# A change to a kernel

A Trainium2 kernel in Tile for eight cores. Each change is traced through the code before it is run; then its result is given, and at the end why.

## The inputs

From the reference program:

~~~python
kernel_name = 'mk_decoder_postln_d1_seqx_r2_634e94'
~~~

The reference program's inputs, by name, type and shape, before any split over the cores:

~~~text
x: bfloat16 [2, 2048, 512]
ctx_1024: bfloat16 [2, 77, 512]
L0_attn_qkv_w: bfloat16 [512, 1536]
L0_attn_qkv_b: bfloat16 [1536]
L0_attn_proj_w: bfloat16 [512, 512]
L0_attn_proj_b: bfloat16 [512]
L0_xattn_Wq: bfloat16 [512, 512]
L0_xattn_Wk: bfloat16 [512, 512]
L0_xattn_Wv: bfloat16 [512, 512]
L0_xattn_Wo: bfloat16 [512, 512]
L0_xattn_bo: bfloat16 [512]
L0_xattn_gx: bfloat16 [512]
L0_xattn_bx: bfloat16 [512]
L0_xattn_gl: bfloat16 [512]
L0_xattn_bl: bfloat16 [512]
L0_ffn_router_w: bfloat16 [8, 512]
L0_ffn_w1: bfloat16 [8, 512, 2048]
L0_ffn_b1: bfloat16 [8, 2048]
L0_ffn_w2: bfloat16 [8, 2048, 512]
L0_ffn_b2: bfloat16 [8, 512]
~~~

## The kernel

This version passes the check below. Parts that the changes do not touch are left out, as marked.

~~~python
import numpy as np
import ml_dtypes
import concourse.bass as bass
import concourse.mybir as mybir
from concourse.kernels.custom_comms.mesh import tile_mesh_allgather_device, tile_mesh_alltoall_device
F32, BF, F16, I32 = mybir.dt.float32, mybir.dt.bfloat16, mybir.dt.float16, mybir.dt.int32
ACT = mybir.ActivationFunctionType
OP = mybir.AluOpType
AX = mybir.AxisListType
SYNC = mybir.DependencyInfo(mybir.DependencyClass.Sync, mybir.DependencyReason.DATA)
GROUPS = [list(range(8))]
ALL = ("core_a", "core_b", "hbm")
EPS = 1e-5
SHIFT = 45.0
W = 516
CAP = 768
NB = CAP // 128
CAPA = 384
NA = CAPA // 128
NK = 3
def input_shard_spec():
    return {
        "x": ("core_a", None, None),
        "ctx_1024": ("core_a", None, None),
        "L0_ffn_w1": (ALL, None, None),
        "L0_ffn_b1": (ALL, None),
        "L0_ffn_w2": (ALL, None, None),
        "L0_ffn_b2": (ALL, None),
    }
def kernel(tc, ins, outs):
    nc = tc.nc
    V, S, G, T = nc.vector, nc.scalar, nc.gpsimd, nc.tensor
# ... lines 33 to 37 left out
    def const(arr, name):
        return nc.inline_tensor(arr, name=name)
    eye = np.eye(128)
    c_idb = const(eye.astype(ml_dtypes.bfloat16), "c_idb")
# ... lines 42 to 53 left out
    c_cf = const(cfa, "c_cf")
    from contextlib import ExitStack
    with ExitStack() as es:
        P1 = es.enter_context(tc.sbuf_pool(name="p1", bufs=1))
        P2 = es.enter_context(tc.sbuf_pool(name="p2", bufs=2))
        PP = es.enter_context(tc.psum_pool(name="pp", bufs=1))
        ppool = ExitStack()
        PS = ppool.enter_context(tc.psum_pool(name="ps", bufs=1))
        DR = es.enter_context(tc.tile_pool(name="dr", bufs=1, space=bass.MemoryType.DRAM))
        xpool = ExitStack()
        PX = xpool.enter_context(tc.sbuf_pool(name="px", bufs=1))
        def ps_m(shape, dt=F32):
            return PP.tile(shape, dt, tag="m", bufs=2, name="ps_m")
        xin = []
        xsh = ins["x"][:, :, :].rearrange("o (q t p) d -> q p (o t) d", q=4, p=128)
        for q in range(4):
            xin.append(PX.tile([128, 4, 512], BF, tag=f"xin{q}", bufs=1, name=f"xin{q}"))
        nc.sync.dma_start(xin[0][:], xsh[0])
        idb = P1.tile([128, 128], BF, name="idb")
        nc.scalar.dma_start(idb[:], c_idb[:, :])
        wqkv = PX.tile([128, 3, 4, 128], BF, name="wqkv")
# ... lines 75 to 77 left out
        vq = PX.tile([2, 128], BF, name="vq")
# ... lines 79 to 81 left out
        cf = P1.tile([128, 11], F32, name="cf")
        nc.scalar.dma_start(cf[:], c_cf[bass.ds(pid, 1), :, :].rearrange("o p c -> (o p) c"))
        eid, io8 = cf[:, 0:1], cf[:, 1:9]
        vr = PX.tile([68, 128], BF, name="vr")
# ... lines 86 to 90 left out
        ones = P1.tile([128, 128], BF, name="ones")
        V.memset(ones[:], 1.0)
        wide = P1.tile([128, 512], BF, name="wide")
        V.memset(wide[:], 0.0)
        idh = P1.tile([128, 128], F16, name="idh")
        V.tensor_copy(idh[:], idb[:])
        bqk32 = P1.tile([128, 2], F32, name="bqk32")
        lnp = P1.tile([128, 4, 4], F32, name="lnp")
        b1 = P1.tile([128, 16], F32, name="b1")
        bvT = PX.tile([128, 4], BF, name="bvT")
        bpr = PX.tile([1, 512], BF, name="bpr")
        rw = P1.tile([128, 4, 8], BF, name="rw")
        def qk_bias():
            pt = ps_m([128, 2], BF)
            T.transpose(pt[:], vq[:], idb[0:2, 0:2])
            V.tensor_copy(bqk32[:], pt[:])
        def small_vectors():
            pt = ps_m([128, 68], BF)
            T.transpose(pt[:], vr[:], idb[0:68, 0:68])
            V.tensor_copy(lnp[:].rearrange("p a b -> p (a b)"), pt[:, 0:16])
            V.tensor_copy(b1[:], pt[:, 16:32])
            V.tensor_copy(bvT[:], pt[:, 64:68])
            V.tensor_copy(rw[:], pt[:, 32:64].rearrange("p (e k) -> p k e", k=4))
        xown = P1.tile([128, 4, 512], BF, name="xown")
        nc.sync.dma_start(xown[:], ins["x"][:, :, :].rearrange("o (q g p) d -> g p (o q) d", q=4, g=4)[bass.ds(g, 1)].rearrange("o p q d -> (o p) q d"))
        wp = P1.tile([128, 4, 512], BF, name="wp")
        nc.sync.dma_start(wp[:], ins["L0_attn_proj_w"][:, :].rearrange("(k p) n -> p k n", p=128))
        def row(name, key, n=512):
            t = P1.tile([1, n], BF, name=name)
            nc.sync.dma_start(t[:], ins[key][:].rearrange("(o n) -> o n", o=1))
            return t
        bp = row("bp", "L0_attn_proj_b")
        bo = row("bo", "L0_xattn_bo")
        b2 = P1.tile([1, 512], BF, name="b2")
        nc.sync.dma_start(b2[:], ins["L0_ffn_b2"][:, :])
        ctx = P1.tile([77, 512], BF, name="ctx")
        nc.sync.dma_start(ctx[:], ins["ctx_1024"][:, :, :].rearrange("o m d -> (o m) d"))
        def kmat(name, key):
            t = (PX if name in ("wk", "wv") else P1).tile([128, 4, 512], BF, name=name)
            nc.sync.dma_start(t[:], ins[key][:, :].rearrange("(k p) n -> p k n", p=128))
            return t
        wk, wv = kmat("wk", "L0_xattn_Wk"), kmat("wv", "L0_xattn_Wv")
        wq, wo = kmat("wq", "L0_xattn_Wq"), kmat("wo", "L0_xattn_Wo")
        cb = P1.tile([128, 3, 128], BF, name="cb")
# ... lines 135 to 137 left out
        w1 = P1.tile([128, 4, 2048], BF, name="w1")
        w2 = P1.tile([128, 16, 512], BF, name="w2")
        def newton_rsqrt(vv, n, tag):
            p = vv.shape[0]
            y = P2.tile([p, n], F32, name="nt_y" + tag)
            t = P2.tile([p, n], F32, name="nt_t" + tag)
            V.tensor_scalar(y[:].bitcast(I32), vv.bitcast(I32), -0.5, 1597463007.0, op0=OP.mult, op1=OP.add)
            for _ in range(3):
                V.tensor_tensor(t[:], y[:], y[:], op=OP.mult)
                V.scalar_tensor_tensor(t[:], t[:], -0.5, vv, op0=OP.mult, op1=OP.mult)
                V.scalar_tensor_tensor(y[:], t[:], 1.5, y[:], op0=OP.add, op1=OP.mult)
            return y
        def stats(src, p, tag):
            st = P2.tile([p, 6], F32, name="st" + tag)
            mv = P2.tile([p, 2], F32, name="mv" + tag)
            V.bn_stats(st[:], src)
            V.bn_aggr(mv[:], st[:])
            return mv
        euler = P1.tile([128, 8], F32, name="euler")
        V.memset(euler[:], float(np.e))
        mhalf = P1.tile([128, 2], F32, name="mhalf")
        V.memset(mhalf[:], -0.5)
        def rs_pair(mv, p, tag):
            vv = P2.tile([p, 2], F32, name="vv" + tag)
            rs = P2.tile([p, 2], F32, name="rs" + tag)
            V.tensor_scalar(vv[:, 0:1], mv[:, 1:2], 1.0, EPS, op0=OP.mult, op1=OP.add)
            V.tensor_scalar(vv[:, 1:2], mv[:, 1:2], 1.0 + EPS, EPS * EPS, op0=OP.mult, op1=OP.add)
            G.tensor_tensor(rs[:], vv[:], mhalf[0:p], op=OP.pow)
            return rs
        qTs = [[P1.tile([128, 512], F16, name=f"qT{i}_{j}") for j in range(2)] for i in range(4)]
        kTs = [P1.tile([128, 512], F16, name=f"kT{i}") for i in range(4)]
        vs = [P1.tile([128, 4, 128], BF, name=f"v{i}") for i in range(4)]
        xTs = [PX.tile([128, 4, 512], BF, name=f"xT{i}") for i in range(4)]
        def proj_q(i):
            p = ps_m([128, 512])
            for k in range(4):
                T.matmul(p[:], wqkv[:, 0, k], xTs[i][:, k], start=(k == 0), stop=(k == 3))
            for j in range(2):
                V.tensor_scalar(qTs[i][j][:], p[:], bqk32[:, 0:1], cf[:, 9 + j : 10 + j], op0=OP.add, op1=OP.mult)
        def proj_k(i):
            p = ps_m([128, 512])
            for k in range(4):
                T.matmul(p[:], wqkv[:, 1, k], xTs[i][:, k], start=(k == 0), stop=(k == 3))
            V.tensor_scalar(kTs[i][:], p[:], bqk32[:, 1:2], None, op0=OP.add)
        def x_transpose(i, t2):
            pt = ps_m([128, 4, 256], BF)
            for t in range(2):
                for k in range(4):
                    T.transpose(pt[:, k, t * 128 : (t + 1) * 128], xin[i][:, t2 * 2 + t, k * 128 : (k + 1) * 128], idb[:])
            V.tensor_copy(xTs[i][:, :, t2 * 256 : (t2 + 1) * 256], pt[:])
        def proj_v(i):
            p = ps_m([128, 4, 128])
            for t in range(4):
                for k in range(4):
                    T.matmul(p[:, t], xTs[i][:, k, t * 128 : (t + 1) * 128], wqkv[:, 2, k], start=(k == 0), stop=(k == 3))
            V.tensor_copy(vs[i][:], p[:])
        def qkv(i):
            x_transpose(i, 0)
            yield 1
            x_transpose(i, 1)
            yield 1
            proj_k(i)
            yield 1
            proj_v(i)
            yield 1
        def later_q(lo, hi):
            for i in range(lo, hi):
                proj_q(i)
                yield 1
        class Fill:
            def __init__(self):
                self.q, self.now, self.due, self.pe, self.scale = [], 0, None, True, 1
            def add(self, gen, delay=0, pe=True):
                self.q.append((self.now + delay, pe, gen))
            def step(self, pe=True):
                self.now += 1
                ran = False
                while self.q:
                    start, first_pe, gen = self.q[0]
                    if self.due is None:
                        due, need = start, first_pe
                    else:
                        due, need = self.due, self.pe
                    if self.now < due or (need and not pe):
                        break
                    ran = True
                    try:
                        v = next(gen)
                        v = v if isinstance(v, int) else v[0]
                        self.due, self.pe = self.now + abs(v) * self.scale, v > 0
                    except StopIteration:
                        self.q.pop(0)
                        self.due = None
                return ran
            def drain(self):
                while self.q:
                    self.step()
        fill, fill2 = Fill(), Fill()
        scores, probs, acc = {}, {}, {}
        chk = P1.tile([128, 96], F32, name="chk")
        def warm(n):
            w = PS.tile([128, 512], F32, tag="s", bufs=2, name="warm")
            for _ in range(n):
                T.matmul(w[:], ones[:], wide[:], start=True, stop=True)
        negmax, sel4 = {}, []
        def row_max(r):
            if not sel4:
                t = PX.tile([8, 8, 128], BF, name="sel4")
                V.tensor_copy(t[:], idb[0:8, 0:8].unsqueeze(2).broadcast_to([8, 8, 128]))
                sel4.append(t)
            nmx = PX.tile([128, 4, 4], BF, name="nmx")
            for qt in range(4):
                for hp in range(2):
                    for h in range(2):
                        r0 = h * 64
                        m2 = P2.tile([128, 2], F32, name="m2")
                        for half in range(2):
                            s = PS.tile([128, 2, 512], F32, tag="s", bufs=2, name="s")
                            for j in range(2):
                                T.matmul(s[:, j], qTs[r][hp][r0 : r0 + 64, qt * 128 : qt * 128 + 128], kTs[half * 2 + j][r0 : r0 + 64, :], start=True, stop=True)
                            V.tensor_reduce(m2[:, half : half + 1], s[:].rearrange("p a b -> p (a b)"), op=OP.max, axis=AX.X)
                        m1 = P2.tile([128, 1], F32, name="m1")
                        V.tensor_reduce(m1[:], m2[:], op=OP.max, axis=AX.X)
                        V.tensor_scalar(nmx[:, qt, hp * 2 + h : hp * 2 + h + 1], m1[:], -1.0, None, op0=OP.mult)
            pt = ps_m([4, 512], BF)
            for qt in range(4):
                T.transpose(pt[:, qt * 128 : qt * 128 + 128], nmx[:, qt], idb[:])
            nmT = PX.tile([4, 512], BF, name="nmT", bufs=2)
            V.tensor_copy(nmT[:], pt[:])
            negmax[r] = nmT
        def s_mm(r, kc, hp):
            s = PS.tile([128, 2, 512], F32, tag="s", bufs=2, name="s")
            kb, kk = kc // 4, (kc % 4) * 128
            for h in range(2):
                r0 = h * 64
                T.matmul(s[:, h], kTs[kb][r0 : r0 + 64, kk : kk + 128], qTs[r][hp][r0 : r0 + 64, :], start=True, stop=r not in negmax)
                if r in negmax:
                    T.matmul(s[:, h], sel4[0][0:4, hp * 2 + h], negmax[r][:], start=False, stop=True)
            scores[r, kc, hp] = s
        def s_exp(r, kc, hp):
            pt = PX.tile([128, 2, 512], BF, name="pt", bufs=6)
            S.activation(pt[:], scores.pop((r, kc, hp))[:], ACT.Exp, bias=0.0 if r in negmax else -SHIFT, scale=float(32 ** -0.5))
            probs[r, kc, hp] = pt
        def av_mm(r, kc, quiet=False):
            if kc == 0:
                acc[r] = (PP.tile([128, 512], F32, name="o"), PP.tile([128, 512], F32, name="sm"))
            o, sm = acc[r]
            pts = [probs.pop((r, kc, hp)) for hp in range(2)]
            for w in range(2):
                for h in range(4):
                    r0 = h * 32
                    lhs = vs[kc // 4][:, kc % 4, r0 : r0 + 32] if w == 0 else ones[:, 0:32]
                    T.matmul((o if w == 0 else sm)[r0 : r0 + 32, :], lhs, pts[h % 2][:, h // 2], start=(kc == 0), stop=(kc == 15), tile_position=(0, r0))
            if quiet and 0 < kc < 15:
                T.matmul(sm[0:32, 0:256], wide[:, 0:32], pts[0][:, 0, 0:256], start=False, stop=False, tile_position=(0, 0))
        def finish(r):
            o, sm = acc.pop(r)
            if r < 3:
                ob = PX.tile([128, 512], F32, name="ob")
                V.tensor_copy(ob[:], o[:])
            else:
                ob = o
            tr = PX.tile([128, 512], F32, name="tr")
# ... lines 301 to 303 left out
            rx = PX.tile([128, 512], F32, name="rx")
            V.tensor_copy(rx[:].rearrange("p (j i) -> p j i", i=32), rq.unsqueeze(2).broadcast_to([128, 16, 32]))
            rc = PX.tile([128, 512], F32, name="rc")
            V.transpose(rc[:], rx[:])
            snd = P2.tile([128, 2, 4, 128], BF, name="snd")
            V.tensor_tensor(snd[:, 0].rearrange("p a b -> p (a b)"), ob[:], rc[:], op=OP.mult)
            V.tensor_copy(snd[:, 1], snd[:, 0])
            return snd[:].rearrange("p b q t -> p (b q) t")
        def attention(on_round):
            seq = [(r, kc) for r in range(4) for kc in range(16)]
            s_mm(0, 0, 0)
            s_mm(0, 0, 1)
            proj_v(0)
            ran = True
            for i, (r, kc) in enumerate(seq):
                for hp in range(2):
                    s_exp(r, kc, hp)
                    if hp == 0 and i > 0:
                        av_mm(*seq[i - 1], quiet=not ran)
                        ran = False
                        if kc == 0:
                            on_round(r - 1, finish(r - 1))
                    ran |= fill.step(pe=hp == 0 or i > 13)
                    ran |= fill2.step()
                    if i + 1 < len(seq):
                        s_mm(*seq[i + 1], hp)
            av_mm(3, 15)
            while fill2.q:
                fill2.step()
        KT = P1.tile([128, 4, 77], BF, name="KT")
        Vc = P1.tile([77, 8, 65], BF, name="Vc")
        wqs = P1.tile([128, 4, 512], BF, name="wqs")
        xpb = P1.tile([128, 4, 512], F32, name="xpb")
        bob = P1.tile([128, 512], F32, name="bob")
        bqc = P1.tile([128, 4], F32, name="bqc")
        def setup():
            small_vectors()
            mv = stats(ctx[:], 77, "c")
            vv = P2.tile([77, 1], F32, name="vvc")
            V.tensor_scalar(vv[:], mv[:, 1:2], 1.0, EPS, op0=OP.mult, op1=OP.add)
            rsc = P2.tile([77, 1], F32, name="rsc")
            G.tensor_tensor(rsc[:], vv[:], mhalf[0:77, 0:1], op=OP.pow)
            blb = PX.tile([128, 4], BF, name="blb")
# ... lines 347 to 350 left out
            cn = PX.tile([77, 512], BF, name="cn")
# ... lines 352 to 356 left out
            cT = PX.tile([128, 4, 77], BF, name="cT")
# ... lines 358 to 376 left out
            p = ps_m([128, 512])
            T.matmul(p[:], ones[0:1, :], bpr[:], start=True, stop=True)
            for r in range(4):
                V.tensor_tensor(xpb[:, r], p[:], xown[:, r], op=OP.add)
            p = ps_m([128, 512])
            T.matmul(p[:], ones[0:1, :], bo[:], start=True, stop=True)
            V.tensor_copy(bob[:], p[:])
            yield 2
# ... lines 385 to 390 left out
        evs = P1.tile([128, 4, 8], F32, name="evs")
        agx = DR.tile([4, 8, 128, W], F16, name="agx")
        agf = DR.tile([4, 8, 128, 512], BF, name="agf")
        fins = [P1.tile([128, 512], BF, name=f"fin{r}") for r in range(4)]
        def phase2(r, rcv, safe=False):
            rsel = P2.tile([128, 4, 128], BF, name="rsel")
# ... lines 397 to 403 left out
            res = P2.tile([128, 512], F32, name="res", bufs=1)
# ... lines 405 to 407 left out
            z = P2.tile([128, 512], BF, name="z", bufs=1)
            V.tensor_scalar(z[:], res[:], mv[:, 0:1], rs[:, 1:2], op0=OP.subtract, op1=OP.mult)
            x1 = P2.tile([128, 512], F32, name="x1", bufs=1)
# ... lines 411 to 416 left out
            lT = P2.tile([128, 4, 128], BF, name="lT", bufs=1)
# ... lines 418 to 425 left out
            QT = P2.tile([128, 4, 128], BF, name="QT", bufs=1)
# ... lines 427 to 429 left out
            if r == 3 and not safe:
                ready = P2.tile([1, 1], F32, name="exp_ready")
                S.activation(ready[:], mhalf[0:1, 0:1], ACT.Exp)
            pe = P2.tile([77, 2, 4, 128], BF, name="pe", bufs=1)
            sx = [ps_m([77, 4, 128]) for _ in range(2)]
            if safe:
                xmT = []
                for par in range(2):
                    sq = PS.tile([128, 4, 77], F32, tag="s", bufs=2, name="sq")
                    for m in range(4):
                        T.matmul(sq[:, m], QT[64 * par : 64 * par + 64, m], KT[64 * par : 64 * par + 64, m], start=True, stop=True)
                    mq = P2.tile([128, 4], F32, name="mq")
                    V.tensor_reduce(mq[:], sq[:], op=OP.max, axis=AX.X)
                    mn = P2.tile([128, 4], BF, name="mn")
                    V.tensor_scalar(mn[:], mq[:], -1.0, None, op0=OP.mult)
                    st = PS.tile([4, 128], BF, tag="s", bufs=2, name="sqt")
                    T.transpose(st[:], mn[:], idb[:])
                    t = PX.tile([4, 128], BF, name="xmT", bufs=2)
                    V.tensor_copy(t[:], st[:])
                    xmT.append(t)
            for m in range(4):
                for par in range(2):
                    T.matmul(sx[par][:, m], KT[64 * par : 64 * par + 64, m], QT[64 * par : 64 * par + 64, m], start=True, stop=not safe)
                    if safe:
                        T.matmul(sx[par][:, m], sel4[0][0:4, m, 0:77], xmT[par][:], start=False, stop=True)
            yield -1, 0, 0.55
            for par in range(2):
                S.activation(pe[:, par], sx[par][:], ACT.Exp, scale=0.125)
            yield 3, 1.3, 0
            an = P2.tile([128, 4, 2, 64], BF, name="an", bufs=1)
            for par in range(2):
                pa = ps_m([128, 4, 65])
                for m in range(4):
                    T.matmul(pa[:, m], pe[:, par, m], Vc[:, 2 * m + par], start=True, stop=True)
                rx8 = chk[:, 64 + r * 8 + par * 4 : 68 + r * 8 + par * 4]
                V.reciprocal(rx8, pa[:, :, 64])
# ... lines 466 to 470 left out
            aT = P2.tile([128, 4, 128], BF, name="aT", bufs=1)
# ... lines 472 to 478 left out
            res2 = P2.tile([128, 512], F32, name="res2", bufs=1)
# ... lines 480 to 482 left out
            xx = P2.tile([128, W], F16, name="xx")
# ... lines 484 to 490 left out
            xr = P2.tile([128, 4, 128], F16, name="xr", bufs=1)
# ... lines 492 to 496 left out
            nm = P2.tile([128, 1], F32, name="nm")
            V.tensor_reduce(nm[:], lg[:], op=OP.max, axis=AX.X)
            nn = P2.tile([128, 1], F32, name="nn")
            V.tensor_scalar(nn[:], nm[:], -1.0, None, op0=OP.mult)
            eq = P2.tile([128, 8], F32, name="eq")
            V.tensor_scalar(eq[:], lg[:], nm[:], None, op0=OP.is_ge)
            V.tensor_tensor(eq[:], eq[:], io8, op=OP.mult)
            ev = P2.tile([128, 1], F32, name="ev")
# ... lines 505 to 508 left out
            el = P2.tile([128, 8], F32, name="el")
            se = P2.tile([128, 1], F32, name="se")
            if r > 1 and not safe:
                V.tensor_scalar(el[:], lg[:], nn[:], None, op0=OP.add)
                ex = P2.tile([128, 8], F32, name="ex")
                G.tensor_tensor(ex[:], euler[:], el[:], op=OP.pow)
                V.tensor_reduce(se[:], ex[:], op=OP.add, axis=AX.X)
            else:
                S.activation(el[:], lg[:], ACT.Exp, bias=nn[:], accum_out=se[:])
            V.reciprocal(se[:], se[:])
            V.tensor_copy(xx[:, 512:513], se[:])
            V.memset(xx[:, 513:W], 0.0)
            tile_mesh_allgather_device(tc, agx[r], xx[:], "R p f -> S R p f", replica_groups=GROUPS, stream="x")
            if r == 1 and not safe:
                fill2.add(route_a(), 4)
                fill2.add(early_slots(), 26)
        onesf = P1.tile([128, 32], F32, name="onesf")
        V.memset(onesf[:], 1.0)
        agrows = agx[:].rearrange("r R p w -> (r R p) w")
        doneA = P1.tile([128, 32], BF, name="doneA")
        V.memset(doneA[:], 0.0)
        blocks = {}
        def flat(ap):
            return ap.rearrange("p (b r g) -> p r b g", b=2, r=4)
        def natural(ap, r=4):
            return ap.rearrange("p (r b g) -> p r b g", r=r, b=2)
        def rank(mk, n, pos, base, tag, pool):
            pp = ps_m([128, 2, n])
            T.matmul(pp[:, 0], tri, mk, start=True, stop=True)
            T.matmul(pp[:, 1], ones[:], mk, start=True, stop=True)
            tot = pool.tile([128, n + 1], F32, name="tot" + tag)
            if base is None:
                V.memset(tot[:, 0:1], -1.0)
                base = -1.0
            else:
                V.tensor_copy(tot[:, 0:1], base)
            V.tensor_tensor_scan(tot[:, 1 : n + 1], onesf[:, 0:n], pp[:, 1], base, op0=OP.mult, op1=OP.add)
            V.tensor_tensor(pos, pp[:, 0], tot[:, 0:n], op=OP.add)
            return tot[:, n : n + 1]
        def split(pos, n, tag, pool):
            posi = pool.tile([128, 2, n], I32, name="posi" + tag)
            V.tensor_copy(posi[:, 0], pos)
            V.tensor_scalar(posi[:, 1], posi[:, 0], 127, None, op0=OP.bitwise_and)
            lob = pool.tile([128, n], BF, name="lob" + tag)
            V.tensor_copy(lob[:], posi[:, 1])
            hi = pool.tile([128, n], F32, name="hi" + tag)
            V.tensor_tensor(hi[:], pos, lob[:], op=OP.subtract)
            return lob, hi
        def one_hot(oh, lob):
            n = lob.shape[1]
            V.tensor_tensor(oh, io.unsqueeze(1).broadcast_to([128, n, 128]), lob.unsqueeze(2).broadcast_to([128, n, 128]), op=OP.is_equal)
        def tables(rhs, hi, mk, c0, hs):
            n = mk.shape[1]
            for i, h in enumerate(hs):
                V.scalar_tensor_tensor(rhs[:, :, 3, i], hi, 128.0 * h, mk, op0=OP.is_equal, op1=OP.mult)
            for c in range(3):
                V.tensor_tensor(rhs[:, :, c], rhs[:, :, 3], tabP[:, c, c0 : c0 + n].unsqueeze(2).broadcast_to([128, n, len(hs)]), op=OP.mult)
        def indices(oh, rhs, nb, names, tag, pool, extra=0, kept=None, counts=None):
            nt = rhs.shape[2]
# ... lines 568 to 571 left out
            ixf = pool.tile([128, nt, nb], F32, name="ixf" + tag)
            V.tensor_copy(ixf[:].rearrange("p c h -> p (c h)"), ip[:])
            gii = P1.tile([128, nb], I32, name="gii" + tag)
            V.scalar_tensor_tensor(gii[:], ixf[:, 0], 128.0, ixf[:, 1], op0=OP.mult, op1=OP.add)
            for b, nm in enumerate(names):
                xg = (P1 if tag == "a" else pool).tile([128, W], F16, name="xg" + nm)
                G.indirect_dma_start(xg[:], None, agrows, bass.IndirectOffsetOnAxis(gii[:, b : b + 1], 0))
                blocks[nm] = dict(xg=xg, b=b, kept=None if kept is None else ixf[:, 4, b : b + 1])
            oi = pool.tile([128, nb], F32, name="oi" + tag)
            V.scalar_tensor_tensor(oi[:], ixf[:, 2], 128.0, ixf[:, 1], op0=OP.mult, op1=OP.add)
            ep = pool.tile([128, nb], F32, name="ep" + tag)
            V.tensor_scalar(ep[:], ixf[:, 3], -8192.0, 8192.0, op0=OP.mult, op1=OP.add)
            oii = pool.tile([128, nb + extra], I32, name="oii" + tag)
# ... lines 585 to 588 left out
            oall = P1.tile([128, 8, nb + extra], I32, name="oall" + tag)
            tile_mesh_allgather_device(tc, oall[:], oii[:], "R p f -> S p R f", replica_groups=GROUPS, stream="e")
            for nm in names:
                blocks[nm]["oall"] = oall
            return oall
        def route_a():
            mk = PX.tile([128, 16], BF, name="mka")
            V.tensor_scalar(mk[:], evs[:, 0:2].rearrange("p r R -> p (r R)"), eid, None, op0=OP.is_equal)
            yield 1
            pos = PX.tile([128, 16], F32, name="posa")
# ... lines 599 to 602 left out
            rhs = PX.tile([128, 16, 4, NA], BF, name="rhsa")
            tables(rhs, hi[:], mk[:], 0, range(NA))
            oh = PX.tile([128, 16, 128], BF, tag="xin0", bufs=1, name="oha")
# ... lines 606 to 608 left out
            yield 2
            indices(oh, rhs, NA, [f"A{b}" for b in range(NA)], "a", PX)
            yield 1
        cnt = P1.tile([128, NK], F32, name="cnt")
        nk = P1.tile([128, 32], F32, name="nk")
        def route_b(pool):
            mk = pool.tile([128, 32], BF, name="mkb")
            V.tensor_scalar(mk[:, 0:24], evs[:, 0:3].rearrange("p r R -> p (r R)"), eid, None, op0=OP.is_equal)
            V.tensor_tensor(mk[:, 0:24], mk[:, 0:24], doneA[:, 0:24], op=OP.subtract)
            yield 1, 2.5, 0
            pos = pool.tile([128, 32], F32, name="posb")
            end = rank(mk[:, 0:24], 24, pos[:, 0:24], None, "e", pool)
            base = pool.tile([128, 1], F32, name="base")
            V.tensor_scalar(base[:], end, 255.0, None, op0=OP.max)
            lob, hi = split(pos[:, 0:24], 24, "e", pool)
            rhs = pool.tile([128, 24, 4, 2], BF, name="rhse")
            tables(rhs, hi[:], mk[:, 0:24], 0, (0, 1))
            oh = pool.tile([128, 32, 128], BF, name="ohb")
            for b0 in range(0, 24, 4):
                yield 1, 0, 0
                one_hot(oh[:, b0 : b0 + 4], lob[:, b0 : b0 + 4])
            yield 1, 0, 0
            indices(oh[:, 0:24], rhs, 2, ["E0", "E1"], "e", pool)
            yield 1, 0, 0.8
            mT = pool.tile([128, 4, 256], F16, name="mT2")
            for j in range(2):
                to_slots(blocks[f"E{j}"]["xg"], mT, j)
            mTs["E0"] = mT
            yield 1, 0, 0.6
            rhl = pool.tile([128, 32, 5, 2], BF, name="rhsl")
            tables(rhl[:, 0:24], hi[:], mk[:, 0:24], 0, (2, 3))
            t2 = pool.tile([128, 96], F32, name="t2")
            V.tensor_scalar(t2[:], chk[:], 1e-30, None, op0=OP.is_ge)
            yield "late"
            m2 = pool.tile([128, 32], BF, name="m2")
            V.tensor_scalar(mk[:, 24:32], evs[:, 3], eid, None, op0=OP.is_equal)
            V.tensor_scalar(flat(m2[:]), evs[:].rearrange("p r (b g) -> p r b g", b=2), eid, None, op0=OP.is_equal)
            yield 1, 0.4, 0
            rank(mk[:, 24:32], 8, pos[:, 24:32], base[:], "l", pool)
            lobl, hil = split(pos[:, 24:32], 8, "l", pool)
            posf = pool.tile([128, 32], F32, name="posf")
            rank(m2[:], 32, posf[:], None, "f", pool)
            one_hot(oh[:, 24:32], lobl[:])
            kept = pool.tile([128, 32], BF, name="kept")
            V.tensor_scalar(natural(kept[:]), flat(posf[:]), float(CAP), None, op0=OP.is_lt)
            tables(rhl[:, 24:32], hil[:], mk[:, 24:32], 24, (2, 3))
            V.tensor_tensor(rhl[:, :, 4], rhl[:, :, 3], kept[:].unsqueeze(2).broadcast_to([128, 32, 2]), op=OP.mult)
            def counts():
                V.scalar_tensor_tensor(t2[:], chk[:], 1e26, t2[:], op0=OP.is_le, op1=OP.mult)
                V.tensor_reduce(cnt[:, 0:1], t2[:], op=OP.add, axis=AX.X)
                V.tensor_scalar(nk[:], evs[:].rearrange("p r R -> p (r R)"), eid, None, op0=OP.is_equal)
                V.scalar_tensor_tensor(nk[:], kept[:], 0.0, nk[:], op0=OP.is_equal, op1=OP.mult)
                t1 = pool.tile([128, 32], F32, name="t1b")
                V.tensor_reduce(t1[:], rhl[:, :, 3], op=OP.add, axis=AX.X)
                V.tensor_tensor(t1[:], nk[:], t1[:], op=OP.is_gt)
                V.tensor_reduce(cnt[:, 1:2], t1[:], op=OP.add, axis=AX.X)
                t3 = pool.tile([128, 32], F32, name="t3b")
                V.tensor_tensor(t3[:], kept[:], mk[:], op=OP.mult)
                V.scalar_tensor_tensor(t3[:], pos[:], 512.0, t3[:], op0=OP.is_ge, op1=OP.mult)
                V.tensor_reduce(cnt[:, 2:3], t3[:], op=OP.add, axis=AX.X)
            yield 1, 3.6, 0.2
            late["oall"] = indices(oh, rhl, 2, ["L0", "L1"], "l", pool, NK, True, counts)
            yield 1, 4.0, 2.0
            for j in range(2):
                mT = pool.tile([128, 4, 128], F16, name=f"mTl{j}")
                to_slots(blocks[f"L{j}"]["xg"], mT, 0)
                mTs[f"L{j}"] = mT
            yield 1, 0, 0.6
        def route_all(pool):
            m2 = pool.tile([128, 32], BF, name="m2r")
            mk = pool.tile([128, 32], BF, name="mkr")
            V.tensor_scalar(mk[:], evs[:].rearrange("p r R -> p (r R)"), eid, None, op0=OP.is_equal)
            V.tensor_copy(flat(m2[:]), natural(mk[:]))
            posf = pool.tile([128, 32], F32, name="posfr")
            rank(m2[:], 32, posf[:], None, "r", pool)
            pos = pool.tile([128, 32], F32, name="posr")
            V.tensor_copy(natural(pos[:]), flat(posf[:]))
            lob, hi = split(pos[:], 32, "r", pool)
            rhs = pool.tile([128, 32, 4, NB], BF, name="rhsr")
            tables(rhs, hi[:], mk[:], 0, range(NB))
            oh = pool.tile([128, 32, 128], BF, name="ohr")
            one_hot(oh[:], lob[:])
            indices(oh, rhs, NB, [f"R{b}" for b in range(NB)], "r", pool)
        late = {}
        def to_slots(xg, mT, j):
            pt = ps_m([128, 4, 128], F16)
            for k in range(4):
                T.transpose(pt[:, k], xg[:, k * 128 : (k + 1) * 128], idh[:])
            V.tensor_copy(mT[:, :, j * 128 : (j + 1) * 128], pt[:])
        def ffn_in(mT, hT, n):
            cut = 4 if n < 256 else 2
            for f in range(16):
                ph = PS.tile([128, 512], F32, tag="s", bufs=4, name="ph")
                for k in range(4):
                    T.matmul(ph[:, 0:n], w1[:, k, f * 128 : (f + 1) * 128], mT[:, k], start=(k == 0), stop=(k == 3))
                    if k % cut == cut - 1 and k < 3:
                        yield cut * (n / 1950 + 0.017)
                S.activation(hT[:, f], ph[:, 0:n], ACT.Gelu, bias=b1[:, f : f + 1])
                yield cut * (n / 1950 + 0.017)
        def ffn_out(hT, j, tag):
            py = PP.tile([128, 512], F32, tag=tag, name="py" + tag)
            T.matmul(py[:], ones[0:1, :], b2[:], start=True, stop=False)
            for f in range(16):
                T.matmul(py[:], hT[:, f, j * 128 : (j + 1) * 128], w2[:, f], start=False, stop=(f == 15))
                if f % 2 and f < 15:
                    yield 0.53
            return py
        def finish_rows(py, blk):
            xg = blk["xg"]
            pr = P2.tile([128, 1], F32, name="pr")
            if blk["kept"] is None:
                V.tensor_copy(pr[:], xg[:, 512:513])
            else:
                V.tensor_tensor(pr[:], xg[:, 512:513], blk["kept"], op=OP.mult)
            yield 0
            zz = P2.tile([128, 512], F32, name="zz")
            V.scalar_tensor_tensor(zz[:], py[:], pr[:], xg[:, 0:512], op0=OP.mult, op1=OP.add)
            yield 0.5
            mv = stats(zz[:], 128, "m")
            vv = P2.tile([128, 1], F32, name="vvm")
            V.tensor_scalar(vv[:], mv[:, 1:2], 1.0, EPS, op0=OP.mult, op1=OP.add)
            rs = P2.tile([128, 1], F32, name="rsm")
            G.tensor_tensor(rs[:], vv[:], mhalf[:, 0:1], op=OP.pow)
            yield 1.3
            ro = PM.tile([128, 512], BF, name="ro", bufs=3)
            V.tensor_scalar(ro[:], zz[:], mv[:, 0:1], rs[:, 0:1], op0=OP.subtract, op1=OP.mult)
            return ro
        pool_q, mTs = [], {}
        groups = set()
        def scatter(idx, src, group):
            sc = G.indirect_dma_start(out_flat, bass.IndirectOffsetOnAxis(idx, 0), src, None, bounds_check=4095, oob_is_err=False).ins
            if group in groups:
                tc.declare_no_dep(sc, group=group, reason="rows of different tokens differ")
            groups.add(group)
            tc.add_to_no_dep_group(group, sc)
        def send(blk, ro, group, now):
            yr = PM.tile([128, 8, 512], BF, name="yr", bufs=3)
            def go():
                tile_mesh_allgather_device(tc, yr[:], ro[:], "R p f -> S p R f", replica_groups=GROUPS, stream="y")
            def row(R):
                return lambda: scatter(blk["oall"][:, R, blk["b"] : blk["b"] + 1], yr[:, R], group)
            pool_q.append((now + 0.7, 0.1, go))
            for R in range(8):
                pool_q.append((now + 6.0, 0.96, row(R)))
        clock = dict(t=0.0, pool=0.0)
        def pump(everything=False):
            while pool_q and (everything or max(pool_q[0][0], clock["pool"]) <= clock["t"]):
                ready, cost, fn = pool_q.pop(0)
                clock["pool"] = max(clock["pool"], ready) + cost
                fn()
        def tick(us):
            clock["t"] += us
            pump()
        def experts(names, group):
            def start(g):
                mT = mTs.get(g[0])
                if mT is None:
                    mT = PM.tile([128, 4, 128 * len(g)], F16, name=f"mT{len(g)}", bufs=2)
                    for j, nm in enumerate(g):
                        to_slots(blocks[nm]["xg"], mT, j)
                    yield 0.3 * len(g)
                hT = PM.tile([128, 16, 128 * len(g)], BF, name=f"hT{len(g)}", bufs=2)
                yield from ffn_in(mT, hT, 128 * len(g))
                return hT
            pend = []
            def drain(us):
                for p in list(pend):
                    p[1] -= us
                    while p[1] <= 0:
                        try:
                            p[1] += next(p[0]) + 1e-6
                        except StopIteration as e:
                            send(p[2], e.value, group, clock["t"])
                            pend.remove(p)
                            break
            def body():
                nxt, n = None, 0
                for i, g in enumerate(names):
                    while nxt is None and g[0] not in mTs and g[0] not in blocks:
                        yield None
                    hT = yield from (nxt or start(g))
                    nxt = None
                    if i + 1 < len(names) and names[i + 1][0] in mTs:
                        nxt = start(names[i + 1])
                        for _ in range(3):
                            c = next(nxt)
                            yield c
                    for j, nm in enumerate(g):
                        py = yield from ffn_out(hT, j, ("o", "sm")[n % 2])
                        n += 1
                        yield 0.5
                        pend.append([finish_rows(py, blocks[nm]), 0.2, blocks[nm]])
            for c in body():
                yield c
                drain(c or 0.3)
            while pend:
                yield 0.3
                drain(0.3)
        def store_round(r):
            yd = PM.tile([128, 8, 512], BF, name="yd", bufs=2)
            tile_mesh_allgather_device(tc, yd[:], fins[r][:], "R p f -> S p R f", replica_groups=GROUPS, stream="f")
            for b in range(2):
                nc.sync.dma_start(out_flat[b * 2048 + r * 512 : b * 2048 + r * 512 + 512, :].rearrange("(g p) d -> p g d", p=128), yd[:, b * 4 : b * 4 + 4])
        def drop_rows():
            nka = PM.tile([128, 8, 32], F32, name="nka")
            tile_mesh_allgather_device(tc, nka[:], nk[:], "R p f -> S p R f", replica_groups=GROUPS, stream="e")
            sm = PM.tile([128, 32], F32, name="nks")
            V.tensor_reduce(sm[:], nka[:].rearrange("p R c -> p c R"), op=OP.add, axis=AX.X)
            V.tensor_scalar(sm[:], sm[:], -8192.0, 8192.0, op0=OP.mult, op1=OP.add)
            rw_ = PM.tile([128, 32], F32, name="rows")
            V.scalar_tensor_tensor(rw_[:], tabP[:, 2], 128.0, tabP[:, 1], op0=OP.mult, op1=OP.add)
            ri = PM.tile([128, 32], I32, name="rowi")
            V.tensor_tensor(ri[:], sm[:], rw_[:], op=OP.add)
            for r in range(4):
                yd = PM.tile([128, 8, 512], BF, name="yd", bufs=2)
                tile_mesh_allgather_device(tc, yd[:], fins[r][:], "R p f -> S p R f", replica_groups=GROUPS, stream="f")
                for R in range(8):
                    scatter(ri[:, r * 8 + R : r * 8 + R + 1], yd[:, R], "drop")
        def redo_code():
            pf = P1.tile([128, 8, NK], BF, name="pf")
            V.tensor_copy(pf[:], late["oall"][:, :, 2 : 2 + NK])
            pk = ps_m([128, 8, NK])
            T.matmul(pk[:], ones[:], pf[:], start=True, stop=True)
            fl = P1.tile([1, 3, 8], F32, name="fl")
            V.tensor_scalar(fl[:, 0], pk[0:1, :, 0], 128.0 * 96, 4.0, op0=OP.is_lt, op1=OP.mult)
            V.tensor_scalar(fl[:, 1], pk[0:1, :, 1], 0.0, None, op0=OP.is_gt)
            V.tensor_scalar(fl[:, 2], pk[0:1, :, 2], 0.0, 2.0, op0=OP.is_gt, op1=OP.mult)
            for i in (1, 2):
                V.tensor_tensor(fl[:, 0], fl[:, 0], fl[:, i], op=OP.add)
            cm = P1.tile([1, 1], F32, name="cm")
            V.tensor_reduce(cm[:], fl[:, 0], op=OP.max, axis=AX.X)
            ci = P1.tile([1, 1], I32, name="ci")
            V.tensor_copy(ci[:], cm[:])
            return ci
        def run(gen):
            for _ in gen:
                pass
        def redo_all():
            for r in range(4):
                row_max(r)
                for kc in range(16):
                    for hp in range(2):
                        s_mm(r, kc, hp)
                        s_exp(r, kc, hp)
                    av_mm(r, kc)
                rcv = P2.tile([128, 8, 128], BF, name="rcv")
                tile_mesh_alltoall_device(tc, rcv[:], finish(r), replica_groups=GROUPS, stream="a")
                run(phase2(r, rcv, safe=True))
        def redo_moe():
            for r in range(4):
                store_round(r)
            route_all(PM)
            run(experts([[f"R{b}"] for b in range(NB)], "redo"))
            pump(True)
        def merge(crit, work):
            due = 0.0
            for v in crit:
                if isinstance(v, str):
                    continue
                _, lat, pe = v
                tick(pe)
                due = max(due, clock["t"] + lat)
                while clock["t"] < due:
                    c = next(work, None)
                    tick(due - clock["t"] if c is None else c)
        def on_round(r, snd):
            rcv = P2.tile([128, 8, 128], BF, name="rcv")
            tile_mesh_alltoall_device(tc, rcv[:], snd, replica_groups=GROUPS, stream="a")
            if r == 0:
                nc.sync.dma_start(w1[:], ins["L0_ffn_w1"][:, :, :].rearrange("o (k p) f -> p (o k) f", p=128))
                nc.sync.dma_start(w2[:], ins["L0_ffn_w2"][:, :, :].rearrange("o (k p) d -> p (o k) d", p=128))
            fill.add(phase2(r, rcv), 7, pe=False)
        ET = mybir.EngineType
        with tc.manual_schedule(engines={ET.PE, ET.Activation, ET.DVE, ET.Pool}):
            warm(8)
            for t2 in range(2):
                x_transpose(0, t2)
            warm(4)
            qk_bias()
            proj_k(0)
            proj_q(0)
            for i in range(1, 4):
                fill.add(qkv(i))
            mTa = [P1.tile([128, 4, 128], F16, name=f"mTa{b}") for b in range(NA)]
            def early_slots():
                for b in range(NA):
                    pt = ps_m([128, 4, 128], F16)
                    xg = blocks[f"A{b}"]["xg"]
                    for k in range(4):
                        T.transpose(pt[:, k], xg[:, k * 128 : (k + 1) * 128], idh[:])
                    V.tensor_copy(mTa[b][:], pt[:])
                    yield 2
            fill.add(later_q(1, 2))
            fill.add(later_q(2, 4), 33)
            fill2.add(setup(), 18)
            attention(on_round)
            assert not fill2.q
            rcv = P2.tile([128, 8, 128], BF, name="rcv")
            tile_mesh_alltoall_device(tc, rcv[:], finish(3), replica_groups=GROUPS, stream="a")
            xpool.close()
            ppool.close()
            PS = ppool.enter_context(tc.psum_pool(name="pt", bufs=1))
            mpool = ExitStack()
            PM = mpool.enter_context(tc.sbuf_pool(name="pm", bufs=1, reuse_waits="tile"))
            mTs.update((f"A{b}", mTa[b]) for b in range(NA))
            def chain():
                yield 1, 4.2, 0
                for _, _, gen in fill.q:
                    yield from gen
                late_gen = route_b(PM)
                next(late_gen)
                yield 1, 3.5, 0
                next(late_gen)
                yield 1, 1.5, 0.1
                pieces = {0: 2, 3: 1, 5: 3, 8: 1, 10: 1, 12: 1}
                for k, v in enumerate(phase2(3, rcv)):
                    for _ in range(pieces.get(k, 0)):
                        w = next(late_gen)
                        v = v if isinstance(w, str) else (v[0], v[1], v[2] + w[2])
                    yield v
                yield 1, 4.2, 0
                yield from late_gen
            work = experts([["A0"], ["A1"], ["A2"], ["E0", "E1"], ["L0"], ["L1"]], "scatter")
            merge(chain(), work)
            for k, c in enumerate(work):
                tick(c)
                if k == 12:
                    ci = redo_code()
            pump(True)
            mpool.close()
        ppool.close()
        code = nc.values_load(ci[:], min_val=0, max_val=7)
        with tc.If(code > 0):
            with tc.If(code < 2) as few:
                with tc.sbuf_pool(name="pf", bufs=1) as PM:
                    drop_rows()
            with few.Else():
                with tc.If(code > 3):
                    with tc.sbuf_pool(name="pa", bufs=1) as PX, tc.psum_pool(name="pv", bufs=1) as PS:
                        redo_all()
                with tc.sbuf_pool(name="pg", bufs=1) as PM, tc.psum_pool(name="pw", bufs=1) as PS:
                    redo_moe()
~~~

## The check

Each version is built for the chip and then run in the instruction-level simulator with its race detector on. The run must end, and the outputs must be finite and agree with the reference within bounds. A version can fail by a data race, a semaphore race, a deadlock, NaN or inf, wrong values, a read of memory that it has not written, or a refusal by the build. The simulator fills memory that was never written with NaN and refuses most reads of bytes that still belong to an earlier tile. Tile gives a tile its slot at its first write; tiles of one tag take their slots in the order in which the code first writes them, while other ready work may be reordered; a deadlock over slots is found when the kernel is built.

## Change 1, to the kernel above

~~~diff
--- before.py
+++ after.py
@@ -643,7 +643,7 @@
             m2 = pool.tile([128, 32], BF, name="m2")
             V.tensor_scalar(mk[:, 24:32], evs[:, 3], eid, None, op0=OP.is_equal)
             V.tensor_scalar(flat(m2[:]), evs[:].rearrange("p r (b g) -> p r b g", b=2), eid, None, op0=OP.is_equal)
-            yield 1, 0.4, 0
+            yield 1, 0.3, 0
             rank(mk[:, 24:32], 8, pos[:, 24:32], base[:], "l", pool)
             lobl, hil = split(pos[:, 24:32], 8, "l", pool)
             posf = pool.tile([128, 32], F32, name="posf")
@@ -720,7 +720,6 @@
                 V.tensor_copy(pr[:], xg[:, 512:513])
             else:
                 V.tensor_tensor(pr[:], xg[:, 512:513], blk["kept"], op=OP.mult)
-            yield 0
             zz = P2.tile([128, 512], F32, name="zz")
             V.scalar_tensor_tensor(zz[:], py[:], pr[:], xg[:, 0:512], op0=OP.mult, op1=OP.add)
             yield 0.5
@@ -750,9 +749,9 @@
             pool_q.append((now + 0.7, 0.1, go))
             for R in range(8):
                 pool_q.append((now + 6.0, 0.96, row(R)))
-        clock = dict(t=0.0, pool=0.0)
+        clock = dict(t=0.0, pool=0.0, free=0.0, next=1e9, hold=False)
         def pump(everything=False):
-            while pool_q and (everything or max(pool_q[0][0], clock["pool"]) <= clock["t"]):
+            while pool_q and not clock["hold"] and (everything or max(pool_q[0][0], clock["pool"]) <= clock["t"]):
                 ready, cost, fn = pool_q.pop(0)
                 clock["pool"] = max(clock["pool"], ready) + cost
                 fn()
@@ -774,13 +773,20 @@
             def drain(us):
                 for p in list(pend):
                     p[1] -= us
-                    while p[1] <= 0:
+                    if p[1] <= 0 and clock["free"] <= clock["t"] <= clock["next"] - 0.3:
                         try:
-                            p[1] += next(p[0]) + 1e-6
+                            p[1] = next(p[0])
                         except StopIteration as e:
                             send(p[2], e.value, group, clock["t"])
                             pend.remove(p)
-                            break
+                        break
+            def force(p):
+                while True:
+                    try:
+                        next(p[0])
+                    except StopIteration as e:
+                        send(p[2], e.value, group, clock["t"])
+                        return
             def body():
                 nxt, n = None, 0
                 for i, g in enumerate(names):
@@ -794,6 +800,8 @@
                             c = next(nxt)
                             yield c
                     for j, nm in enumerate(g):
+                        while len(pend) >= 2:
+                            force(pend.pop(0))
                         py = yield from ffn_out(hT, j, ("o", "sm")[n % 2])
                         n += 1
                         yield 0.5
@@ -868,9 +876,12 @@
                 _, lat, pe = v
                 tick(pe)
                 due = max(due, clock["t"] + lat)
+                clock["free"] = clock["t"] + (lat if lat > 2 else 0.6 * lat)
+                clock["next"] = due
                 while clock["t"] < due:
                     c = next(work, None)
                     tick(due - clock["t"] if c is None else c)
+            clock["free"], clock["next"] = 0.0, 1e9
         def on_round(r, snd):
             rcv = P2.tile([128, 8, 128], BF, name="rcv")
             tile_mesh_alltoall_device(tc, rcv[:], snd, replica_groups=GROUPS, stream="a")
@@ -920,14 +931,21 @@
                 yield 1, 3.5, 0
                 next(late_gen)
                 yield 1, 1.5, 0.1
-                pieces = {0: 2, 3: 1, 5: 3, 8: 1, 10: 1, 12: 1}
+                pieces = {0: 2, 3: 1, 5: 3, 8: 1, 13: 1}
                 for k, v in enumerate(phase2(3, rcv)):
                     for _ in range(pieces.get(k, 0)):
                         w = next(late_gen)
                         v = v if isinstance(w, str) else (v[0], v[1], v[2] + w[2])
                     yield v
-                yield 1, 4.2, 0
-                yield from late_gen
+                yield 1, 0.2, 0
+                clock["hold"] = True
+                w = next(late_gen)
+                yield 1, 4.0, 0
+                for w in late_gen:
+                    if "L1" in blocks:
+                        clock["hold"] = False
+                    if not isinstance(w, str):
+                        yield w
             work = experts([["A0"], ["A1"], ["A2"], ["E0", "E1"], ["L0"], ["L1"]], "scatter")
             merge(chain(), work)
             for k, c in enumerate(work):
~~~

### Trace

1. The hunks, in order.
- `route_b`: latency number 0.4 becomes 0.3 in a yield. No buffer is touched.
- `finish_rows`: a `yield 0` between `pr` and `zz` goes.
- `clock` gains `free`, `next`, `hold`; `pump` stops while `hold` is set. This touches `ro`, `yr` (3 buffers each) and the Pool order.
- `drain`: at most one stage per call, gated by `free` and `next`. New `force` runs a finisher to its end.
- `body`: `force` while two or more are pending, ahead of `ffn_out`. This touches PSUM tags "o" and "sm".
- `merge`: sets `free` and `next`, and resets them at its end.
- `chain`: `pieces` 10 and 12 become 13; hold is set after `phase2(3)`; the rest of `late_gen` is iterated by hand.

2. The `route_b` yields are counted. (1) after `mk`; (2)-(7) the six one-hot pieces; (8) ahead of `indices` for E; (9) after it; (10) after `to_slots` for E; (11) "late"; (12) after `m2`; (13) after `counts` is defined; (14) after `indices` for L; (15) after the L slots. `chain` consumes two first. The old pieces, 2+1+3+1+1+1 = 9, reach (11). The new ones, 2+1+3+1+1 = 8, reach (10). The new `w = next(late_gen)` then takes (11), dropping the string, and the loop gets (12) to (15). Nothing is skipped.

3. Does `phase2` yield at index 13? Several of its lines are left out, so this cannot be counted. If it does not, only (9) is reached there. The later `next` then takes (10), and the loop meets "late", which `isinstance(w, str)` drops before going on. All of `route_b` is still emitted in its own order.

4. Are inputs of the late part available? `t2` reads `chk` and `mk[:, 24:32]` reads `evs[:, 3]`. Both now come after the whole of `phase2(3)` has been emitted, so their writers precede them in code. For `chk` that is later than before. No read moved ahead of its writer.

5. Can `hold` stay set? `indices` for L fills `blocks["L0"]` and `blocks["L1"]` before yield (14). On `w` = (12) and (13) the test `"L1" in blocks` fails; on (14) it holds and `hold` becomes False. The later `pump(True)` therefore works, and so does the one in `redo_moe`. No scatter is lost.

6. Does the hold starve `ro`? The tag has 3 slots, and a fourth `ro` first written ahead of the first block's `go` would make VectorE wait for a Pool instruction placed behind VectorE-dependent Pool work. A single block costs 16 * 4*(128/1950+0.017) = 5.3 plus 7*0.53+0.5 = 4.2, so about 9.5 units. E0/E1 costs 9.5 and then 4.2 each. The hold lasts about 4.0 + 0.3 + 3.6 plus PE costs, near 8.2. At most two blocks can finish inside it. Before it, the eight scatters of a block cost 7.7, so ordinarily one block may still await its `go`. That makes three unsent `ro`, which fit.

7. After release, does the backlog persist? `clock["pool"]` did not advance during the hold. `pump` compares `max(ready, pool)` with the current time, so overdue entries pop at once until the pool clock catches up. `ro` recovers. `yr` is first written in `go`, and the queue is FIFO, so block n+3's `go` follows all eight rows of block n. Three slots suffice.

8. PSUM tags "o" and "sm" have one slot each. Block n reuses the slot of block n-2. Trip n=0: `pend` is empty. Trip n=1: at most block 0 is pending. Trip n=2: if 0 and 1 are both pending, `force(pend.pop(0))` emits block 0's `zz`, its last reader, ahead of the first matmul into "o". Last trip n=6 (L1): block 4 is forced if pending. At most one older block stays open, on the other tag. Without `force` the gating could have placed the read behind the reuse; this line closes it.

9. `force` against `drain`: `force` runs inside `body`, while `drain` runs between its yields, so no generator is re-entered. `force` pops first, and the `break` after `pend.remove(p)` leaves the loop over `list(pend)`. Both end in `send`, so each block is sent once. `zz`, `pr`, `vvm` and `rsm` have two buffers, and only two finishers can be open.

10. Does the gate ever hang the tail? `while pend` yields 0.3 and advances the clock inside `merge`. After `merge`, `free` = 0.0 and `next` = 1e9, so the gate is open. In `redo_moe` the clock stands still, but 0.0 <= t <= 1e9 - 0.3 holds and p[1] falls with each `drain`. It terminates.

11. `finish_rows` without `yield 0`: `pr` is written by VectorE and read as a scalar by the next VectorE op. The Trainium skill's VectorE page warns that a same-engine read-after-write needs a semaphore; Tile tracks the dependency through `pr` and inserts it, whatever the generator yields.

12. E slots move to index 13, two `ps_m` tiles of tag "m" (2 slots). Could a live "m" tile of `phase2` span that yield? The `sx` pair is consumed right after its yield -1, which comes well before the router. Whether `lg` is a PSUM tile across a yield lies in left-out lines, so this stays open and unscored.

13. `ci`: after `merge`, L0 and L1 leave some fifty items. At least L1's 16+8 follow, so k == 12 is reached and `redo_code` reads `late["oall"]`, set at step (14).

14. Collective order is decided by the same host-side clock on every core, so streams "y", "x" and "e" issue alike everywhere. The new operands are host numbers; no instruction is new.

15. Weighing: the printed lines show a reordering with every resource bound kept. The riskiest new point is the delayed reading of `py`, closed by `while len(pend) >= 2: force(pend.pop(0))`; next is the hold, closed by the "L1" test. The remaining doubt is a slot deadlock over tag "m" in unseen lines. The forecast is a pass.

Verdict before the run: it passes the check (chance of passing: 82 in 100).

### Result

The version passed the check.

## Why change 1 passed

A near version deadlocked:

~~~text
concourse.bass_interp.DeadlockException: Deadlock detected!
Tile zz_3178 (needed by I-3179, InstTensorScalarPtr from kernel.py::724) is waiting for a slot of tag 'zz' (without tag= or offset=, a tile's tag is its name) of pool 'p2' (bufs=2); all of that tag's slots are held by zz_2892, zz_3168.
Tile pyo_3236 (needed by I-3237, InstMatmult from kernel.py::710) is waiting for a slot of tag 'o' of pool 'pp' (bufs=1); all of that tag's slots are held by pyo_2927.
If the tiles on a line above must be live at the same time, raise bufs= for their tag or give some of them another tag.
[cut]
~~~

From that version to this one:

~~~diff
--- before.py
+++ after.py
@@ -781,4 +781,11 @@
                             pend.remove(p)
                         break
+            def force(p):
+                while True:
+                    try:
+                        next(p[0])
+                    except StopIteration as e:
+                        send(p[2], e.value, group, clock["t"])
+                        return
             def body():
                 nxt, n = None, 0
@@ -794,4 +801,6 @@
                             yield c
                     for j, nm in enumerate(g):
+                        while len(pend) >= 2:
+                            force(pend.pop(0))
                         py = yield from ffn_out(hT, j, ("o", "sm")[n % 2])
                         n += 1
~~~

The easiest place to break was a finisher held back by the new gate `clock["free"] <= clock["t"] <= clock["next"] - 0.3`. Each finisher is the last reader of its `py` and holds one `zz` until `ro` is written. "o" and "sm" have one slot each, used alternately, and `zz` has two.

`while len(pend) >= 2:` with `force(pend.pop(0))`, placed ahead of `ffn_out`, leaves at most one older finisher open. That one belongs to the preceding block and so sits on the other PSUM tag. The oldest is emitted through `zz`, `ro` and `send` before its PSUM tag is written again. After the append, at most two finishers share the two `zz` slots.

The near version has the gate but lacks these lines. Its message shows both shortages: `zz_3178` waits while `zz_2892` and `zz_3168` hold both slots, and `pyo_3236` waits on `pyo_2927`. A third finisher asked for `zz` before an older one had been emitted as far as the `ro` that frees its slot. The wait for "o" may only follow from that: the blocked I-3179 itself reads a `py`, is numbered ahead of I-3237, and may be the reader that `pyo_2927` waits for.

The deciding rule comes from the message and the code: a tile needs a free slot, and where, under `manual_schedule`, only a later instruction on the same engine frees one, Tile deadlocks at build. The near version therefore gave no program for a chip.

The trace in hindsight. The forecast was right. Step 8 decided it, with step 9's two-finisher bound on `zz`; the message names both tags, though step 8 spoke only of PSUM. 

Step 6's bound of two finishing blocks in the hold is an estimate: the declared numbers give 4.0 + 0.3 + 0.2 + 3.6 = 8.1, but blocks already pending were not counted, so the `ro` margin was not proved. The pass settles that the built schedule meets no `ro` deadlock. It also closes step 12's doubt over tag "m", which, like step 3's index 13, rested on left-out lines of `phase2`.

To carry over. When a change delays the emission of the last reader of a rotating tile, count how many such readers can be open against the slots of every tag they hold, PSUM and SBUF alike, and look for a line that forces the oldest out before its slot is written again.
